# A change to a kernel

A Trainium2 kernel in Tile for eight cores. Each change is traced through the code before it is run; then its result is given, and at the end why.

## The inputs

From the reference program:

~~~python
kernel_name = 'mk_macaron_d1_jaxref_r8_5e8370'
_drawn_inputs = setup_float32
def setup_float32(seed: int=0):
    np.random.seed(seed)
    _w = jnp.asarray
    def _L0_attn_setup():
        import jax, jax.numpy as jnp
        import numpy as np
        B, T, D, H = (4, 256, 128, 16)
        E = D // H
        DH = D // 4
        key = jax.random.key(0)
        ks = jax.random.split(key, 9)
        s = D ** (-0.5)
        return {'x': jax.random.normal(ks[0], (B, T, D), jnp.float32), 'q_w': jax.random.normal(ks[1], (D, D), jnp.float32) * s, 'k_w': jax.random.normal(ks[2], (D, D), jnp.float32) * s, 'v_w': jax.random.normal(ks[3], (D, D), jnp.float32) * s, 'o_w': jax.random.normal(ks[4], (D, D), jnp.float32) * s, 'cs_w1': jax.random.normal(ks[5], (DH, D), jnp.float32) * s, 'cs_b1': jnp.zeros((DH,), jnp.float32), 'cs_w2': jax.random.normal(ks[6], (H, DH), jnp.float32) * DH ** (-0.5), 'cs_b2': jnp.zeros((H,), jnp.float32), 'decay_params': jax.random.normal(ks[7], (H, E), jnp.float32) + 3.0}
    _L0_attn_in = _L0_attn_setup()
    def _L0_ffn_setup():
        import jax, jax.numpy as jnp
        import numpy as np
        def _binarize(w):
            alpha = jax.lax.stop_gradient(jnp.mean(jnp.abs(w), axis=1, keepdims=True))
            bw = alpha * jnp.sign(w)
            return w + jax.lax.stop_gradient(bw - w)
        key = jax.random.key(0)
        k1, k2, k3, k4, k5 = jax.random.split(key, 5)
        D, H = (128, 512)
        x = jax.random.normal(k1, (64, 196, D), dtype=jnp.float32)
        w1 = jax.random.normal(k2, (H, D), dtype=jnp.float32) * 0.02
        b1 = jax.random.normal(k3, (H,), dtype=jnp.float32) * 0.02
        w2 = jax.random.normal(k4, (D, H), dtype=jnp.float32) * 0.02
        b2 = jax.random.normal(k5, (D,), dtype=jnp.float32) * 0.02
        return {'x': x, 'w1': w1, 'b1': b1, 'w2': w2, 'b2': b2}
    _L0_ffn_in = _L0_ffn_setup()
    _d = {'L0_attn_x': _L0_attn_in['x'], 'L0_attn_q_w': _L0_attn_in['q_w'], 'L0_attn_k_w': _L0_attn_in['k_w'], 'L0_attn_v_w': _L0_attn_in['v_w'], 'L0_attn_o_w': _L0_attn_in['o_w'], 'L0_attn_cs_w1': _L0_attn_in['cs_w1'], 'L0_attn_cs_b1': _L0_attn_in['cs_b1'], 'L0_attn_cs_w2': _L0_attn_in['cs_w2'], 'L0_attn_cs_b2': _L0_attn_in['cs_b2'], 'L0_attn_decay_params': _L0_attn_in['decay_params'], 'L0_ffn_w1': _L0_ffn_in['w1'], 'L0_ffn_b1': _L0_ffn_in['b1'], 'L0_ffn_w2': _L0_ffn_in['w2'], 'L0_ffn_b2': _L0_ffn_in['b2']}
    _x0 = _d['L0_attn_x']
    _d['L0_attn_x'] = jax.random.normal(jax.random.fold_in(jax.random.key(0), 1), (32, 256, 128), dtype=_x0.dtype)
    del _x0
    return _d
def setup_float32(seed=0):
    import zlib
    import numpy as np
    out = dict(_drawn_inputs(seed))
    spreads = {'L0_attn_cs_b1': (0.0, 0.419), 'L0_attn_cs_b2': (0.0, 0.1)}
    factors = {'L0_ffn_b1': 8.0, 'L0_ffn_b2': 4.233}
    for name, (base, spread) in spreads.items():
        noise = np.random.default_rng([zlib.crc32(name.encode()), seed]).standard_normal(out[name].shape)
        drawn = base * np.exp(spread * noise) if base else spread * noise
        out[name] = jnp.asarray(drawn.astype(out[name].dtype))
    for name, factor in factors.items():
        out[name] = (out[name] * factor).astype(out[name].dtype)
    return out
def setup_inputs():
    return {k: jnp.asarray(v).astype(jnp.bfloat16) for k, v in setup_float32(0).items()}
~~~

## The kernel

This version passes the check below.

~~~python
from concourse import bass, mybir
from concourse.libnrt import (
    CoreAddress,
    get_dma_mask_from_physical,
    logical_to_physical_core_id,
)
BF = mybir.dt.bfloat16
F32 = mybir.dt.float32
AF = mybir.ActivationFunctionType
OP = mybir.AluOpType
AX = mybir.AxisListType
ENG = mybir.EngineType
EPS = 1e-5
NB = 4
C = 128
D = 128
def input_shard_spec():
    return {"L0_attn_x": (("core_a", "core_b", "hbm"), None, None)}
def kernel(tc, ins, outs):
    nc = tc.nc
    ins = {n: a[:] if not isinstance(a, bass.AP) else a for n, a in ins.items()}
    x, out = ins["L0_attn_x"], outs[0]
    out = out if isinstance(out, bass.AP) else out[:]
    qw, kw, vw, ow = (ins[f"L0_attn_{n}_w"] for n in "qkvo")
    V, S, G, T = nc.vector, nc.scalar, nc.gpsimd, nc.tensor
    mm = T.matmul
    groups = [list(range(8))]
    def bc(ap, n, axis=1):
        shape = list(ap.shape)
        return ap.unsqueeze(axis).to_broadcast(shape[:axis] + [n] + shape[axis:])
    with (
        tc.sbuf_pool(name="const", bufs=1) as cp,
        tc.sbuf_pool(name="work", bufs=2) as wp,
        tc.psum_pool(name="big", bufs=2) as pb,
        tc.psum_pool(name="small", bufs=4) as ps,
        tc.tile_pool(name="dram", bufs=4, space=bass.MemoryType.DRAM) as dp,
    ):
        every = cp.tile([128, NB, 8, 2 * D], BF, name="every")
        with tc.collective(replica_groups=groups, shared_outs=[every[:]], sems=NB) as cc:
            xs = cp.tile([128, NB, 2, D], BF, name="xs")
            xv = x.rearrange("b (c r) d -> c b r d", r=2)
            w1s = cp.tile([128, 4, D], BF, name="w1s")
            w2s = cp.tile([128, 512], BF, name="w2s")
            aw = cp.tile([128, 4, D], BF, name="aw")
            c1 = cp.tile([32, D], BF, name="c1")
            c2 = cp.tile([16, 32], BF, name="c2")
            b1r = cp.tile([1, 512], BF, name="b1r")
            b2c = cp.tile([128, 1], BF, name="b2c")
            cb1 = cp.tile([32, 1], BF, name="cb1")
            cb2 = cp.tile([128, 1], BF, name="cb2")
            dec = cp.tile([128, 1], BF, name="dec")
            nc.sync.dma_start(out=xs[:, 0], in_=xv[:, 0])
            nc.scalar.dma_start(out=w1s[:], in_=ins["L0_ffn_w1"].rearrange("(p j) d -> p j d", j=4))
            nc.sync.dma_start(out=w2s[:], in_=ins["L0_ffn_w2"])
            nc.sync.dma_start(out=xs[:, 1:], in_=xv[:, 1:])
            nc.scalar.dma_start(out=b1r[:], in_=ins["L0_ffn_b1"].unsqueeze(0))
            nc.sync.dma_start(out=aw[:, 0], in_=qw)
            nc.scalar.dma_start(out=aw[:, 1], in_=kw)
            nc.sync.dma_start(out=aw[:, 2], in_=vw)
            nc.scalar.dma_start(out=b2c[:], in_=ins["L0_ffn_b2"].unsqueeze(1))
            nc.sync.dma_start(out=aw[:, 3], in_=ow)
            nc.sync.dma_start(out=c1[:], in_=ins["L0_attn_cs_w1"])
            nc.sync.dma_start(out=c2[:], in_=ins["L0_attn_cs_w2"])
            nc.sync.dma_start(out=cb1[:], in_=ins["L0_attn_cs_b1"].unsqueeze(1))
            nc.sync.dma_start(out=cb2[:], in_=bc(ins["L0_attn_cs_b2"], 8).unsqueeze(2))
            nc.sync.dma_start(out=dec[:], in_=ins["L0_attn_decay_params"].rearrange("h (e o) -> (h e) o", o=1))
            idt = cp.tile([128, 128], BF, name="idt")
            G.memset(idt[:], 0.0)
            G.affine_select(out=idt[:], in_=idt[:], compare_op=OP.not_equal, fill=1.0, base=0,
                            pattern=[[-1, 128]], channel_multiplier=1)
            nhalf = cp.tile([128, 8], F32, name="nhalf")
            G.memset(nhalf[:], -0.5)
            ones = cp.tile([1, 256], BF, name="ones")
            V.memset(ones[:], 1.0)
            beta = cp.tile([128, 1], F32, name="beta")
            V.memset(beta[:], (EPS / D) ** 0.5)
            cen = cp.tile([128, D + 1], BF, name="cen")
            V.tensor_scalar(cen[:, :D], idt[:], 1.0 / D, None, OP.subtract)
            V.memset(cen[:, D:], 1.0 / D)
            L2s, qEs, PEs = [], [], []
            for b in range(NB):
                L2 = cp.tile([128, C], F32, name=f"L2_{b}")
                qE = cp.tile([128, C], BF, name=f"qE_{b}")
                G.memset(L2[:, 0:1], 0.0)
                G.memset(qE[:, C - 1:], 0.0)
                L2s.append(L2)
                qEs.append(qE)
            for b in range(2):
                P_E = cp.tile([128, 8, C + 2], BF, name=f"PE_{b}")
                G.memset(P_E[:, :, 0:2], 0.0)
                PEs.append(P_E)
            a1 = cp.tile([128, 4], F32, name="a1")
            V.tensor_reduce(a1[:], w1s[:], AX.X, OP.add, apply_absolute_value=True)
            sg1 = cp.tile([128, 4, D], BF, name="sg1")
            S.sign(sg1[:], w1s[:])
            for j in range(4):
                V.tensor_scalar(sg1[:, j], sg1[:, j], a1[:, j:j + 1], 1.0 / D, OP.mult, OP.mult)
            W1T = cp.tile([128, 4, 128], BF, name="W1T")
            p = ps.tile([128, 512], F32, tag="sm", name="p")
            for j in range(4):
                mm(p[:, j * 128:(j + 1) * 128], sg1[:, j], idt[:], start=True, stop=True)
            S.copy(W1T[:].rearrange("p j h -> p (j h)"), p[:])
            a2 = cp.tile([128, 1], F32, name="a2")
            V.tensor_reduce(a2[:], w2s[:], AX.X, OP.add, apply_absolute_value=True)
            sg2 = cp.tile([128, 512], BF, name="sg2")
            S.sign(sg2[:], w2s[:])
            V.tensor_scalar(sg2[:], sg2[:], a2[:], 0.5 / 512, OP.mult, OP.mult)
            sg2v = sg2[:].rearrange("d (p j) -> d j p", j=4)
            W2A = cp.tile([128, 4, 130], BF, name="W2A")
            W2F = cp.tile([128, 4, 128], BF, name="W2F")
            for i in range(2):
                p = ps.tile([128, 512], F32, tag="sm", name="p")
                pv = p[:, :260].rearrange("p (j n) -> p j n", j=2)
                for j in range(2):
                    mm(pv[:, j, :129], sg2v[:, 2 * i + j], cen[:], start=True, stop=True)
                V.tensor_copy(W2A[:, 2 * i:2 * i + 2, :129], pv[:, :, :129])
            p = ps.tile([128, 512], F32, tag="sm", name="p")
            for j in range(4):
                mm(p[:, j * 128:(j + 1) * 128], sg2v[:, j], idt[:], start=True, stop=True)
            V.tensor_copy(W2F[:].rearrange("p j h -> p (j h)"), p[:])
            b2h = cp.tile([128, 1], BF, name="b2h")
            V.tensor_scalar(b2h[:], b2c[:], 0.5, None, OP.mult)
            b2A = cp.tile([1, 260], BF, name="b2A")
            p = ps.tile([128, 512], F32, tag="sm", name="p")
            mm(p[0:1, :129], b2h[:], cen[:], start=True, stop=True)
            mm(p[0:1, 130:258], b2h[:], idt[:], start=True, stop=True)
            V.tensor_copy(b2A[:, :129], p[0:1, :129])
            V.tensor_copy(b2A[:, 130:258], p[0:1, 130:258])
            b2F = b2A[:, 130:258]
            WT = cp.tile([128, 416], BF, name="WT")
            p = ps.tile([128, 512], F32, tag="sm", name="p")
            for j in range(3):
                mm(p[:, j * 128:(j + 1) * 128], aw[:, j], idt[:], start=True, stop=True)
            mm(p[:, 384:416], c1[:], idt[0:32, 0:32], start=True, stop=True)
            V.tensor_copy(WT[:], p[:, :416])
            c2T = cp.tile([32, 128], BF, name="c2T")
            BO = cp.tile([128, 128], BF, name="BO")
            E16 = cp.tile([16, 16, 8], BF, name="E16")
            V.tensor_copy(E16[:], bc(idt[0:16, 0:16], 8, 2))
            E16f = E16[:].rearrange("k h e -> k (h e)")
            p = ps.tile([128, 512], F32, tag="sm", name="p")
            mm(p[0:32, 0:128], c2[:], E16f, start=True, stop=True)
            mm(p[:, 128:256], E16f, E16f, start=True, stop=True)
            V.tensor_copy(c2T[:], p[0:32, 0:128])
            V.tensor_copy(BO[:], p[:, 128:256])
            owr = cp.tile([128, 8, 16, 8], BF, name="owr")
            G.tensor_copy(owr[:].rearrange("d f h e -> d f h e"),
                          aw[:, 3].rearrange("d (h f) -> d f h", f=8).unsqueeze(3).to_broadcast([128, 8, 16, 8]))
            OWA = cp.tile([128, 9, 130], BF, name="OWA")
            for i in range(3):
                p = ps.tile([128, 512], F32, tag="sm", name="p")
                pv = p[:, :390].rearrange("p (j n) -> p j n", j=3)
                for j in range(3):
                    f = 3 * i + j
                    w = owr[:, f].rearrange("d h e -> d (h e)") if f < 8 else aw[:, 3]
                    mm(pv[:, j, :129], w, cen[:], start=True, stop=True)
                V.tensor_copy(OWA[:, 3 * i:3 * i + 3, :129], pv[:, :, :129])
            la = cp.tile([128, 1], F32, name="la")
            lb = cp.tile([128, 1], F32, name="lb")
            S.activation(la[:], dec[:], AF.Tanh, scale=0.5)
            V.tensor_scalar(lb[:], la[:], 0.55, 0.55, OP.mult, OP.add)
            V.tensor_scalar(la[:], la[:], 0.05, 0.05, OP.mult, OP.add)
            cb2h = cp.tile([128, 1], F32, name="cb2h")
            V.tensor_scalar(cb2h[:], cb2[:], 0.5, None, OP.mult)
            cb1f = cp.tile([32, 1], F32, name="cb1f")
            V.tensor_copy(cb1f[:], cb1[:])
            def to_T(xn):
                p = ps.tile([128, 512], F32, tag="sm", name="p")
                for r in range(2):
                    mm(p[:, r * C:(r + 1) * C], xn[:, r], idt[:], start=True, stop=True)
                xT = wp.tile([128, 2 * C], BF, name="xT", bufs=3)
                S.copy(xT[:], p[:, :2 * C])
                return xT
            def ffn_in(xT):
                h = pb.tile([128, 4, 2 * C], F32, tag="big", name="h")
                g = wp.tile([128, 4, 2 * C], BF, name="g", bufs=2)
                b1v = b1r[:].rearrange("o (p j) -> o j p", j=4)
                for j in range(4):
                    mm(h[:, j], b1v[:, j], ones[:], start=True, stop=False)
                    mm(h[:, j], W1T[:, j], xT[:], start=False, stop=True)
                for i in range(2):
                    S.activation(g[:, 2 * i:2 * i + 2], h[:, 2 * i:2 * i + 2], AF.Gelu)
                return g
            def norm(p):
                xa = wp.tile([128, 2, 130], BF, name="xa", bufs=4)
                S.copy(xa[:, :, :129], p[:, :, :129])
                var = wp.tile([128, 2], F32, name="var", bufs=4)
                for r in range(2):
                    j = wp.tile([128, D], BF, name="junk")
                    S.activation(j[:], p[:, r, :D], AF.Square, scale=D ** -0.5, bias=beta[:],
                                 accum_out=var[:, r:r + 1])
                rs = wp.tile([128, 2], F32, name="rs", bufs=4)
                G.tensor_tensor(rs[:], var[:], nhalf[:, 0:2], OP.pow)
                xn = wp.tile([128, 2, D], BF, name="xn", bufs=3)
                for r in range(2):
                    V.tensor_scalar(xn[:, r], xa[:, r, :D], rs[:, r:r + 1], None, OP.mult)
                return xa, xn
            def stage_a(b):
                st = wp.tile([128, 2, 6], F32, name="st")
                mv = wp.tile([128, 2, 2], F32, name="mv")
                for r in range(2):
                    V.bn_stats(st[:, r], xs[:, b, r])
                    V.bn_aggr(mv[:, r], st[:, r])
                ve = wp.tile([128, 2], F32, name="ve")
                V.tensor_scalar(ve[:], mv[:, :, 1], EPS, None, OP.add)
                rs = wp.tile([128, 2], F32, name="rs0")
                G.tensor_tensor(rs[:], ve[:], nhalf[:, 0:2], OP.pow)
                xa = wp.tile([128, 2, 130], BF, name="xa0", bufs=3)
                xn = wp.tile([128, 2, D], BF, name="xn0")
                V.tensor_copy(xa[:, :, D], mv[:, :, 0])
                for r in range(2):
                    V.tensor_scalar(xa[:, r, :D], xs[:, b, r], mv[:, r, 0:1], None, OP.subtract)
                    V.tensor_scalar(xn[:, r], xs[:, b, r], mv[:, r, 0:1], rs[:, r:r + 1], OP.subtract, OP.mult)
                g = ffn_in(to_T(xn))
                p = ps.tile([128, 512], F32, tag="sm", name="p")
                pv = p[:, :260].rearrange("p (r n) -> p r n", r=2)
                for r in range(2):
                    mm(pv[:, r, :129], ones[:, :C], b2A[:, :129], start=True, stop=False)
                    mm(pv[:, r, :129], idt[:], xa[:, r, :129], start=False, stop=False)
                    for j in range(4):
                        mm(pv[:, r, :129], g[:, j, r * C:(r + 1) * C], W2A[:, j, :129], start=False, stop=j == 3)
                return norm(pv)
            def stage_b(b, x1, xn):
                xT = to_T(xn)
                p2 = ps.tile([128, 512], F32, tag="sm", name="p")
                mm(p2[:, 0:256], WT[:, 256:384], xT[:], start=True, stop=True)
                mm(p2[0:32, 256:512], WT[:, 384:416], xT[:], start=True, stop=True)
                p1 = ps.tile([128, 512], F32, tag="sm", name="p")
                for j in range(2):
                    mm(p1[:, j * 256:(j + 1) * 256], WT[:, j * 128:(j + 1) * 128], xT[:], start=True, stop=True)
                v = wp.tile([128, 2, C], BF, name="v", bufs=3)
                S.copy(v[:].rearrange("p r c -> p (r c)"), p2[:, 0:256])
                vd = dp.tile([128, 256], BF, name="vd")
                nc.sync.dma_start(out=vd[:], in_=v[:].rearrange("p r c -> p (r c)"))
                vb = wp.tile([128, 8, 2, C], BF, name="vb")
                nc.sync.dma_start(out=vb[:].rearrange("p f r c -> p (f r c)"),
                                  in_=bc(vd[:].rearrange("(h f) t -> h (f t)", f=8), 8))
                th1 = wp.tile([32, 256], BF, name="th1")
                S.activation(th1[:], p2[0:32, 256:512], AF.Tanh, bias=cb1f[:])
                qk = wp.tile([128, 2, 2, C], BF, name="qk")
                S.copy(qk[:].rearrange("p a r c -> p (a r c)"), p1[:])
                p3 = ps.tile([128, 512], F32, tag="sm", name="p")
                mm(p3[:, 0:256], c2T[:], th1[:], start=True, stop=True)
                lam = wp.tile([128, 2, C], F32, name="lam")
                lamf = lam[:].rearrange("p r c -> p (r c)")
                S.activation(lamf, p3[:, 0:256], AF.Tanh, scale=0.5, bias=cb2h[:])
                G.tensor_scalar(lamf, lamf, la[:], lb[:], OP.mult, OP.add)
                G.tensor_scalar(lamf, lamf, 0.9995, 0.0, OP.min, OP.max)
                L2, qE = L2s[b], qEs[b]
                qkd = wp.tile([128, C], BF, name="qkd")
                V.tensor_tensor(qkd[:], qk[:, 0, 0], qk[:, 1, 0], OP.mult)
                V.tensor_tensor(L2[:, 1:], lam[:, 0, 1:], lam[:, 1, 1:], OP.mult)
                V.tensor_tensor(qE[:, :C - 1], qk[:, 0, 0, 1:], lam[:, 0, 1:], OP.mult)
                V.tensor_tensor(qk[:, 1, 0], qk[:, 1, 0], lam[:, 1], OP.mult)
                kv = wp.tile([128, 8, 2, C], BF, name="kv")
                kvf = kv[:].rearrange("p f r c -> p f (r c)")
                V.tensor_tensor(kvf, vb[:].rearrange("p f r c -> p f (r c)"),
                                bc(qk[:, 1].rearrange("p r c -> p (r c)"), 8), OP.mult)
                U = pb.tile([128, 8, C], F32, tag="big", name="U")
                for i in range(2):
                    for r in range(2):
                        mm(U[:, 4 * i:4 * i + 4], idt[:], kv[:, 4 * i:4 * i + 4, r], start=r == 0, stop=r == 1)
                St = wp.tile([128, 8, C], BF, name="St")
                L8 = wp.tile([128, 8, C], F32, name="L8")
                G.tensor_copy(L8[:], bc(L2[:], 8))
                fl = "p f c -> p (f c)"
                V.tensor_tensor_scan(St[:].rearrange(fl), L8[:].rearrange(fl), U[:].rearrange(fl), 0.0, OP.mult, OP.add)
                P_E = PEs[b % 2]
                P_O = wp.tile([128, 8, C], BF, name="P_O")
                V.tensor_tensor(P_E[:, :, 2:], St[:], bc(qE[:], 8), OP.mult)
                V.tensor_tensor(P_O[:], St[:], bc(qk[:, 0, 1], 8), OP.mult)
                p4 = ps.tile([128, 512], F32, tag="sm", name="p")
                mm(p4[:, :C], BO[:], qkd[:], start=True, stop=True)
                yd = wp.tile([128, C], BF, name="yd")
                V.tensor_tensor(yd[:], p4[:, :C], v[:, 0], OP.mult)
                p5 = ps.tile([128, 512], F32, tag="sm", name="p")
                pv = p5[:, :260].rearrange("p (r n) -> p r n", r=2)
                mm(pv[:, 0, :129], idt[:], x1[:, 0, :129], start=True, stop=False)
                mm(pv[:, 0, :129], yd[:], OWA[:, 8, :129], start=False, stop=False)
                for f in range(8):
                    mm(pv[:, 0, :129], P_E[:, f, 1:C + 1], OWA[:, f, :129], start=False, stop=f == 7)
                mm(pv[:, 1, :129], idt[:], x1[:, 1, :129], start=True, stop=False)
                for f in range(8):
                    mm(pv[:, 1, :129], P_O[:, f], OWA[:, f, :129], start=False, stop=f == 7)
                return norm(pv)
            def stage_c(b, x2, xn):
                xf = wp.tile([128, 2, D], BF, name="xf")
                for r in range(2):
                    mf = wp.tile([128, 1], F32, name="mf", bufs=4)
                    G.tensor_copy(mf[:], x2[:, r, D:D + 1])
                    G.tensor_scalar(xf[:, r], x2[:, r, :D], mf[:], 0.0, OP.add, OP.add)
                g = ffn_in(to_T(xn))
                p = ps.tile([128, 512], F32, tag="sm", name="p")
                for r in range(2):
                    o = p[:, r * D:(r + 1) * D]
                    mm(o, ones[:, :C], b2F, start=True, stop=False)
                    mm(o, idt[:], xf[:, r], start=False, stop=False)
                    for j in range(4):
                        mm(o, g[:, j, r * C:(r + 1) * C], W2F[:, j], start=False, stop=j == 3)
                ob = cp.tile([128, 2 * D], BF, name=f"ob{b}")
                S.copy(ob[:], p[:, :2 * D])
                return ob
            ov = out.rearrange("(k b) (c r) d -> b c k (r d)", b=NB, r=2)
            n_in = []
            s1, s2, obs = {}, {}, {}
            for t in range(NB + 2):
                if t < NB:
                    s1[t] = stage_a(t)
                if 0 <= t - 1 < NB:
                    s2[t - 1] = stage_b(t - 1, *s1[t - 1])
                if 0 <= t - 2 < NB:
                    b = t - 2
                    obs[b] = stage_c(b, *s2[b])
                    nc.sync.dma_start(out=ov[b, :, 0], in_=obs[b][:])
                    for arm in tc.SwitchCoreId([ENG.Pool], n=128):
                        rank = arm.logical % 8
                        if rank == 0:
                            continue
                        home = logical_to_physical_core_id(arm.logical - rank, arm.node_id_4)
                        to = CoreAddress.from_physical(home)
                        mask = get_dma_mask_from_physical(int(arm) % 128, home)
                        cc.remote_dma(every[:, b, rank], obs[b][:], remote_sem=cc.sems[b],
                                      pid=to.pnc, routing_id=to.rid, dma_engine_mask=mask)
            for arm in tc.SwitchCoreId([ENG.Pool, ENG.SP], n=128):
                if arm.logical % 8:
                    continue
                n = sum(
                    get_dma_mask_from_physical(
                        logical_to_physical_core_id(arm.logical + r, arm.node_id_4), int(arm) % 128
                    ).bit_count()
                    for r in range(1, 8)
                )
                cc.wait_entry_barrier(synchronizes=[])
                for b in range(NB):
                    cc.wait_inc(cc.sems[b], n, acquire=[every[:, b]])
                    nc.sync.dma_start(out=ov[b, :, 1:], in_=every[:, b, 1:])
~~~

## The check

Each version is built for the chip and then run in the instruction-level simulator with its race detector on. The run must end, and the outputs must be finite and agree with the reference within bounds. A version can fail by a data race, a semaphore race, a deadlock, NaN or inf, wrong values, a read of memory that it has not written, or a refusal by the build. The simulator fills memory that was never written with NaN and refuses most reads of bytes that still belong to an earlier tile. Tile gives a tile its slot at its first write; tiles of one tag take their slots in the order in which the code first writes them, while other ready work may be reordered; a deadlock over slots is found when the kernel is built.

## Change 1, to the kernel above

~~~diff
--- before.py
+++ after.py
@@ -31,12 +31,14 @@
     with (
         tc.sbuf_pool(name="const", bufs=1) as cp,
         tc.sbuf_pool(name="work", bufs=2) as wp,
-        tc.psum_pool(name="big", bufs=2) as pb,
-        tc.psum_pool(name="small", bufs=4) as ps,
+        tc.psum_pool(name="bank", bufs=8) as ps,
         tc.tile_pool(name="dram", bufs=4, space=bass.MemoryType.DRAM) as dp,
     ):
+        def bank():
+            return ps.tile([128, 512], F32, tag="bank", name="bank")
         every = cp.tile([128, NB, 8, 2 * D], BF, name="every")
         with tc.collective(replica_groups=groups, shared_outs=[every[:]], sems=NB) as cc:
+            S.preload_act_table(AF.Gelu)
             xs = cp.tile([128, NB, 2, D], BF, name="xs")
             xv = x.rearrange("b (c r) d -> c b r d", r=2)
             w1s = cp.tile([128, 4, D], BF, name="w1s")
@@ -44,39 +46,45 @@
             aw = cp.tile([128, 4, D], BF, name="aw")
             c1 = cp.tile([32, D], BF, name="c1")
             c2 = cp.tile([16, 32], BF, name="c2")
-            b1r = cp.tile([1, 512], BF, name="b1r")
+            b1p = cp.tile([128, 512], BF, name="b1p")
             b2c = cp.tile([128, 1], BF, name="b2c")
             cb1 = cp.tile([32, 1], BF, name="cb1")
             cb2 = cp.tile([128, 1], BF, name="cb2")
             dec = cp.tile([128, 1], BF, name="dec")
+            wu = cp.tile([128, 512], BF, name="wu")
+            V.memset(wu[:], 0.0)
+            V.memset(b1p[:], 0.0)
             nc.sync.dma_start(out=xs[:, 0], in_=xv[:, 0])
             nc.scalar.dma_start(out=w1s[:], in_=ins["L0_ffn_w1"].rearrange("(p j) d -> p j d", j=4))
             nc.sync.dma_start(out=w2s[:], in_=ins["L0_ffn_w2"])
+            nc.scalar.dma_start(out=aw[:, 2], in_=vw)
             nc.sync.dma_start(out=xs[:, 1:], in_=xv[:, 1:])
-            nc.scalar.dma_start(out=b1r[:], in_=ins["L0_ffn_b1"].unsqueeze(0))
+            nc.scalar.dma_start(out=b1p[0:1, :], in_=ins["L0_ffn_b1"].unsqueeze(0))
             nc.sync.dma_start(out=aw[:, 0], in_=qw)
-            nc.scalar.dma_start(out=aw[:, 1], in_=kw)
-            nc.sync.dma_start(out=aw[:, 2], in_=vw)
-            nc.scalar.dma_start(out=b2c[:], in_=ins["L0_ffn_b2"].unsqueeze(1))
-            nc.sync.dma_start(out=aw[:, 3], in_=ow)
-            nc.sync.dma_start(out=c1[:], in_=ins["L0_attn_cs_w1"])
-            nc.sync.dma_start(out=c2[:], in_=ins["L0_attn_cs_w2"])
-            nc.sync.dma_start(out=cb1[:], in_=ins["L0_attn_cs_b1"].unsqueeze(1))
-            nc.sync.dma_start(out=cb2[:], in_=bc(ins["L0_attn_cs_b2"], 8).unsqueeze(2))
-            nc.sync.dma_start(out=dec[:], in_=ins["L0_attn_decay_params"].rearrange("h (e o) -> (h e) o", o=1))
+            nc.sync.dma_start(out=aw[:, 1], in_=kw)
             idt = cp.tile([128, 128], BF, name="idt")
             G.memset(idt[:], 0.0)
             G.affine_select(out=idt[:], in_=idt[:], compare_op=OP.not_equal, fill=1.0, base=0,
                             pattern=[[-1, 128]], channel_multiplier=1)
-            nhalf = cp.tile([128, 8], F32, name="nhalf")
+            nhalf = cp.tile([128, 2], F32, name="nhalf")
             G.memset(nhalf[:], -0.5)
-            ones = cp.tile([1, 256], BF, name="ones")
+            G.dma_start(out=b2c[:], in_=ins["L0_ffn_b2"].unsqueeze(1))
+            G.dma_start(out=c1[:], in_=ins["L0_attn_cs_w1"])
+            G.dma_start(out=c2[:], in_=ins["L0_attn_cs_w2"])
+            G.dma_start(out=cb1[:], in_=ins["L0_attn_cs_b1"].unsqueeze(1))
+            G.dma_start(out=cb2[:], in_=bc(ins["L0_attn_cs_b2"], 8).unsqueeze(2))
+            G.dma_start(out=dec[:], in_=ins["L0_attn_decay_params"].rearrange("h (e o) -> (h e) o", o=1))
+            G.dma_start(out=aw[:, 3], in_=ow)
+            p = bank()
+            for i in range(10):
+                mm(p[:], wu[:, 0:128], wu[:], start=True, stop=True)
+            ones = cp.tile([128, 256], BF, name="ones")
             V.memset(ones[:], 1.0)
             beta = cp.tile([128, 1], F32, name="beta")
             V.memset(beta[:], (EPS / D) ** 0.5)
             cen = cp.tile([128, D + 1], BF, name="cen")
+            V.memset(cen[:, D:], 1.0 / D)
             V.tensor_scalar(cen[:, :D], idt[:], 1.0 / D, None, OP.subtract)
-            V.memset(cen[:, D:], 1.0 / D)
             L2s, qEs, PEs = [], [], []
             for b in range(NB):
                 L2 = cp.tile([128, C], F32, name=f"L2_{b}")
@@ -89,97 +97,109 @@
                 P_E = cp.tile([128, 8, C + 2], BF, name=f"PE_{b}")
                 G.memset(P_E[:, :, 0:2], 0.0)
                 PEs.append(P_E)
-            a1 = cp.tile([128, 4], F32, name="a1")
-            V.tensor_reduce(a1[:], w1s[:], AX.X, OP.add, apply_absolute_value=True)
-            sg1 = cp.tile([128, 4, D], BF, name="sg1")
-            S.sign(sg1[:], w1s[:])
-            for j in range(4):
-                V.tensor_scalar(sg1[:, j], sg1[:, j], a1[:, j:j + 1], 1.0 / D, OP.mult, OP.mult)
+            b2A = cp.tile([128, 130], BF, name="b2A")
+            b2F = cp.tile([128, 128], BF, name="b2F")
+            V.memset(b2A[:], 0.0)
+            V.memset(b2F[:], 0.0)
             W1T = cp.tile([128, 4, 128], BF, name="W1T")
-            p = ps.tile([128, 512], F32, tag="sm", name="p")
-            for j in range(4):
-                mm(p[:, j * 128:(j + 1) * 128], sg1[:, j], idt[:], start=True, stop=True)
-            S.copy(W1T[:].rearrange("p j h -> p (j h)"), p[:])
-            a2 = cp.tile([128, 1], F32, name="a2")
-            V.tensor_reduce(a2[:], w2s[:], AX.X, OP.add, apply_absolute_value=True)
-            sg2 = cp.tile([128, 512], BF, name="sg2")
-            S.sign(sg2[:], w2s[:])
-            V.tensor_scalar(sg2[:], sg2[:], a2[:], 0.5 / 512, OP.mult, OP.mult)
-            sg2v = sg2[:].rearrange("d (p j) -> d j p", j=4)
+            def setup_w1():
+                a1 = cp.tile([128, 4], F32, name="a1")
+                V.tensor_reduce(a1[:], w1s[:], AX.X, OP.add, apply_absolute_value=True)
+                sg1 = cp.tile([128, 4, D], BF, name="sg1")
+                S.sign(sg1[:], w1s[:])
+                for j in range(4):
+                    V.tensor_scalar(sg1[:, j], sg1[:, j], a1[:, j:j + 1], 1.0 / D, OP.mult, OP.mult)
+                p = bank()
+                for j in range(4):
+                    mm(p[:, j * 128:(j + 1) * 128], sg1[:, j], idt[:], start=True, stop=True)
+                S.copy(W1T[:].rearrange("p j h -> p (j h)"), p[:])
             W2A = cp.tile([128, 4, 130], BF, name="W2A")
             W2F = cp.tile([128, 4, 128], BF, name="W2F")
-            for i in range(2):
-                p = ps.tile([128, 512], F32, tag="sm", name="p")
-                pv = p[:, :260].rearrange("p (j n) -> p j n", j=2)
-                for j in range(2):
-                    mm(pv[:, j, :129], sg2v[:, 2 * i + j], cen[:], start=True, stop=True)
-                V.tensor_copy(W2A[:, 2 * i:2 * i + 2, :129], pv[:, :, :129])
-            p = ps.tile([128, 512], F32, tag="sm", name="p")
-            for j in range(4):
-                mm(p[:, j * 128:(j + 1) * 128], sg2v[:, j], idt[:], start=True, stop=True)
-            V.tensor_copy(W2F[:].rearrange("p j h -> p (j h)"), p[:])
+            sg2 = cp.tile([128, 512], BF, name="sg2")
+            sg2v = sg2[:].rearrange("d (p j) -> d j p", j=4)
             b2h = cp.tile([128, 1], BF, name="b2h")
-            V.tensor_scalar(b2h[:], b2c[:], 0.5, None, OP.mult)
-            b2A = cp.tile([1, 260], BF, name="b2A")
-            p = ps.tile([128, 512], F32, tag="sm", name="p")
-            mm(p[0:1, :129], b2h[:], cen[:], start=True, stop=True)
-            mm(p[0:1, 130:258], b2h[:], idt[:], start=True, stop=True)
-            V.tensor_copy(b2A[:, :129], p[0:1, :129])
-            V.tensor_copy(b2A[:, 130:258], p[0:1, 130:258])
-            b2F = b2A[:, 130:258]
+            def setup_w2():
+                a2 = cp.tile([128, 1], F32, name="a2")
+                V.tensor_reduce(a2[:], w2s[:], AX.X, OP.add, apply_absolute_value=True)
+                S.sign(sg2[:], w2s[:])
+                V.tensor_scalar(sg2[:], sg2[:], a2[:], 0.5 / 512, OP.mult, OP.mult)
+                for i in range(2):
+                    p = bank()
+                    pv = p[:, :260].rearrange("p (j n) -> p j n", j=2)
+                    for j in range(2):
+                        mm(pv[:, j, :129], sg2v[:, 2 * i + j], cen[:], start=True, stop=True)
+                    V.tensor_copy(W2A[:, 2 * i:2 * i + 2, :129], pv[:, :, :129])
+                V.tensor_scalar(b2h[:], b2c[:], 0.5, None, OP.mult)
+                p = bank()
+                mm(p[0:1, :129], b2h[:], cen[:], start=True, stop=True)
+                mm(p[0:1, 130:258], b2h[:], idt[:], start=True, stop=True)
+                V.tensor_copy(b2A[0:1, :129], p[0:1, :129])
+                V.tensor_copy(b2F[0:1, :], p[0:1, 130:258])
+            def setup_w2f():
+                p = bank()
+                for j in range(4):
+                    mm(p[:, j * 128:(j + 1) * 128], sg2v[:, j], idt[:], start=True, stop=True)
+                S.copy(W2F[:].rearrange("p j h -> p (j h)"), p[:])
             WT = cp.tile([128, 416], BF, name="WT")
-            p = ps.tile([128, 512], F32, tag="sm", name="p")
-            for j in range(3):
-                mm(p[:, j * 128:(j + 1) * 128], aw[:, j], idt[:], start=True, stop=True)
-            mm(p[:, 384:416], c1[:], idt[0:32, 0:32], start=True, stop=True)
-            V.tensor_copy(WT[:], p[:, :416])
             c2T = cp.tile([32, 128], BF, name="c2T")
             BO = cp.tile([128, 128], BF, name="BO")
             E16 = cp.tile([16, 16, 8], BF, name="E16")
-            V.tensor_copy(E16[:], bc(idt[0:16, 0:16], 8, 2))
-            E16f = E16[:].rearrange("k h e -> k (h e)")
-            p = ps.tile([128, 512], F32, tag="sm", name="p")
-            mm(p[0:32, 0:128], c2[:], E16f, start=True, stop=True)
-            mm(p[:, 128:256], E16f, E16f, start=True, stop=True)
-            V.tensor_copy(c2T[:], p[0:32, 0:128])
-            V.tensor_copy(BO[:], p[:, 128:256])
-            owr = cp.tile([128, 8, 16, 8], BF, name="owr")
-            G.tensor_copy(owr[:].rearrange("d f h e -> d f h e"),
-                          aw[:, 3].rearrange("d (h f) -> d f h", f=8).unsqueeze(3).to_broadcast([128, 8, 16, 8]))
-            OWA = cp.tile([128, 9, 130], BF, name="OWA")
-            for i in range(3):
-                p = ps.tile([128, 512], F32, tag="sm", name="p")
-                pv = p[:, :390].rearrange("p (j n) -> p j n", j=3)
-                for j in range(3):
-                    f = 3 * i + j
-                    w = owr[:, f].rearrange("d h e -> d (h e)") if f < 8 else aw[:, 3]
-                    mm(pv[:, j, :129], w, cen[:], start=True, stop=True)
-                V.tensor_copy(OWA[:, 3 * i:3 * i + 3, :129], pv[:, :, :129])
+            wvr = cp.tile([128, 8, 16, 8], BF, name="wvr")
             la = cp.tile([128, 1], F32, name="la")
             lb = cp.tile([128, 1], F32, name="lb")
-            S.activation(la[:], dec[:], AF.Tanh, scale=0.5)
-            V.tensor_scalar(lb[:], la[:], 0.55, 0.55, OP.mult, OP.add)
-            V.tensor_scalar(la[:], la[:], 0.05, 0.05, OP.mult, OP.add)
             cb2h = cp.tile([128, 1], F32, name="cb2h")
-            V.tensor_scalar(cb2h[:], cb2[:], 0.5, None, OP.mult)
             cb1f = cp.tile([32, 1], F32, name="cb1f")
-            V.tensor_copy(cb1f[:], cb1[:])
+            def setup_attn():
+                p = bank()
+                for j in range(3):
+                    mm(p[:, j * 128:(j + 1) * 128], aw[:, j], idt[:], start=True, stop=True)
+                mm(p[:, 384:416], c1[:], idt[0:32, 0:32], start=True, stop=True)
+                S.copy(WT[:], p[:, :416])
+                G.tensor_copy(wvr[:], WT[:, 256:384].rearrange("d (h f) -> d f h", f=8)
+                              .unsqueeze(3).to_broadcast([128, 8, 16, 8]))
+                V.tensor_copy(E16[:], bc(idt[0:16, 0:16], 8, 2))
+                E16f = E16[:].rearrange("k h e -> k (h e)")
+                p = bank()
+                mm(p[0:32, 0:128], c2[:], E16f, start=True, stop=True)
+                mm(p[:, 128:256], E16f, E16f, start=True, stop=True)
+                V.tensor_copy(c2T[:], p[0:32, 0:128])
+                V.tensor_copy(BO[:], p[:, 128:256])
+                S.activation(la[:], dec[:], AF.Tanh, scale=0.5)
+                V.tensor_scalar(lb[:], la[:], 0.55, 0.55, OP.mult, OP.add)
+                V.tensor_scalar(la[:], la[:], 0.05, 0.05, OP.mult, OP.add)
+                V.tensor_scalar(cb2h[:], cb2[:], 0.5, None, OP.mult)
+                V.tensor_copy(cb1f[:], cb1[:])
+            owr = cp.tile([128, 8, 16, 8], BF, name="owr")
+            OWA = cp.tile([128, 9, 130], BF, name="OWA")
+            def setup_ow():
+                G.tensor_copy(owr[:], aw[:, 3].rearrange("d (h f) -> d f h", f=8)
+                              .unsqueeze(3).to_broadcast([128, 8, 16, 8]))
+                for i in range(3):
+                    p = bank()
+                    pv = p[:, :390].rearrange("p (j n) -> p j n", j=3)
+                    for j in range(3):
+                        f = 3 * i + j
+                        w = owr[:, f].rearrange("d h e -> d (h e)") if f < 8 else aw[:, 3]
+                        mm(pv[:, j, :129], w, cen[:], start=True, stop=True)
+                    S.copy(OWA[:, 3 * i:3 * i + 3, :129], pv[:, :, :129])
             def to_T(xn):
-                p = ps.tile([128, 512], F32, tag="sm", name="p")
+                p = bank()
                 for r in range(2):
                     mm(p[:, r * C:(r + 1) * C], xn[:, r], idt[:], start=True, stop=True)
                 xT = wp.tile([128, 2 * C], BF, name="xT", bufs=3)
                 S.copy(xT[:], p[:, :2 * C])
                 return xT
+            b1v = b1p[:].rearrange("o (p j) -> o j p", j=4)
             def ffn_in(xT):
-                h = pb.tile([128, 4, 2 * C], F32, tag="big", name="h")
                 g = wp.tile([128, 4, 2 * C], BF, name="g", bufs=2)
-                b1v = b1r[:].rearrange("o (p j) -> o j p", j=4)
-                for j in range(4):
-                    mm(h[:, j], b1v[:, j], ones[:], start=True, stop=False)
-                    mm(h[:, j], W1T[:, j], xT[:], start=False, stop=True)
                 for i in range(2):
-                    S.activation(g[:, 2 * i:2 * i + 2], h[:, 2 * i:2 * i + 2], AF.Gelu)
+                    h = bank()
+                    for k in range(2):
+                        j = 2 * i + k
+                        hk = h[:, k * 256:(k + 1) * 256]
+                        mm(hk, b1v[:, j], ones[:], start=True, stop=False)
+                        mm(hk, W1T[:, j], xT[:], start=False, stop=True)
+                    S.activation(g[:, 2 * i:2 * i + 2].rearrange("p j t -> p (j t)"), h[:], AF.Gelu)
                 return g
             def norm(p):
                 xa = wp.tile([128, 2, 130], BF, name="xa", bufs=4)
@@ -190,29 +210,33 @@
                     S.activation(j[:], p[:, r, :D], AF.Square, scale=D ** -0.5, bias=beta[:],
                                  accum_out=var[:, r:r + 1])
                 rs = wp.tile([128, 2], F32, name="rs", bufs=4)
-                G.tensor_tensor(rs[:], var[:], nhalf[:, 0:2], OP.pow)
+                G.tensor_tensor(rs[:], var[:], nhalf[:], OP.pow)
                 xn = wp.tile([128, 2, D], BF, name="xn", bufs=3)
                 for r in range(2):
                     V.tensor_scalar(xn[:, r], xa[:, r, :D], rs[:, r:r + 1], None, OP.mult)
                 return xa, xn
-            def stage_a(b):
+            def stage_a0(b):
                 st = wp.tile([128, 2, 6], F32, name="st")
                 mv = wp.tile([128, 2, 2], F32, name="mv")
                 for r in range(2):
                     V.bn_stats(st[:, r], xs[:, b, r])
+                for r in range(2):
                     V.bn_aggr(mv[:, r], st[:, r])
                 ve = wp.tile([128, 2], F32, name="ve")
                 V.tensor_scalar(ve[:], mv[:, :, 1], EPS, None, OP.add)
                 rs = wp.tile([128, 2], F32, name="rs0")
-                G.tensor_tensor(rs[:], ve[:], nhalf[:, 0:2], OP.pow)
-                xa = wp.tile([128, 2, 130], BF, name="xa0", bufs=3)
-                xn = wp.tile([128, 2, D], BF, name="xn0")
+                G.tensor_tensor(rs[:], ve[:], nhalf[:], OP.pow)
+                xa = wp.tile([128, 2, 130], BF, name="xa0", bufs=4)
+                xn = wp.tile([128, 2, D], BF, name="xn0", bufs=4)
+                for r in range(2):
+                    V.tensor_scalar(xa[:, r, :D], xs[:, b, r], mv[:, r, 0:1], None, OP.subtract)
                 V.tensor_copy(xa[:, :, D], mv[:, :, 0])
                 for r in range(2):
-                    V.tensor_scalar(xa[:, r, :D], xs[:, b, r], mv[:, r, 0:1], None, OP.subtract)
-                    V.tensor_scalar(xn[:, r], xs[:, b, r], mv[:, r, 0:1], rs[:, r:r + 1], OP.subtract, OP.mult)
+                    V.tensor_scalar(xn[:, r], xa[:, r, :D], rs[:, r:r + 1], None, OP.mult)
+                return xa, xn
+            def stage_a(xa, xn):
                 g = ffn_in(to_T(xn))
-                p = ps.tile([128, 512], F32, tag="sm", name="p")
+                p = bank()
                 pv = p[:, :260].rearrange("p (r n) -> p r n", r=2)
                 for r in range(2):
                     mm(pv[:, r, :129], ones[:, :C], b2A[:, :129], start=True, stop=False)
@@ -222,58 +246,74 @@
                 return norm(pv)
             def stage_b(b, x1, xn):
                 xT = to_T(xn)
-                p2 = ps.tile([128, 512], F32, tag="sm", name="p")
+                p2 = bank()
+                mm(p2[0:32, 256:512], WT[:, 384:416], xT[:], start=True, stop=True)
                 mm(p2[:, 0:256], WT[:, 256:384], xT[:], start=True, stop=True)
-                mm(p2[0:32, 256:512], WT[:, 384:416], xT[:], start=True, stop=True)
-                p1 = ps.tile([128, 512], F32, tag="sm", name="p")
+                p1 = bank()
                 for j in range(2):
                     mm(p1[:, j * 256:(j + 1) * 256], WT[:, j * 128:(j + 1) * 128], xT[:], start=True, stop=True)
+                th1 = wp.tile([32, 256], BF, name="th1")
+                S.activation(th1[:], p2[0:32, 256:512], AF.Tanh, bias=cb1f[:])
                 v = wp.tile([128, 2, C], BF, name="v", bufs=3)
                 S.copy(v[:].rearrange("p r c -> p (r c)"), p2[:, 0:256])
-                vd = dp.tile([128, 256], BF, name="vd")
-                nc.sync.dma_start(out=vd[:], in_=v[:].rearrange("p r c -> p (r c)"))
-                vb = wp.tile([128, 8, 2, C], BF, name="vb")
-                nc.sync.dma_start(out=vb[:].rearrange("p f r c -> p (f r c)"),
-                                  in_=bc(vd[:].rearrange("(h f) t -> h (f t)", f=8), 8))
-                th1 = wp.tile([32, 256], BF, name="th1")
-                S.activation(th1[:], p2[0:32, 256:512], AF.Tanh, bias=cb1f[:])
+                by_dma = b > 0
+                if by_dma:
+                    vd = dp.tile([128, 256], BF, name="vd")
+                    nc.sync.dma_start(out=vd[:], in_=v[:].rearrange("p r c -> p (r c)"))
+                    vb = wp.tile([128, 8, 2 * C], BF, name="vb")
+                    nc.sync.dma_start(out=vb[:].rearrange("p f t -> p (f t)"),
+                                      in_=bc(vd[:].rearrange("(h f) t -> h (f t)", f=8), 8))
+                p3 = bank()
+                mm(p3[:, 0:256], c2T[:], th1[:], start=True, stop=True)
                 qk = wp.tile([128, 2, 2, C], BF, name="qk")
                 S.copy(qk[:].rearrange("p a r c -> p (a r c)"), p1[:])
-                p3 = ps.tile([128, 512], F32, tag="sm", name="p")
-                mm(p3[:, 0:256], c2T[:], th1[:], start=True, stop=True)
                 lam = wp.tile([128, 2, C], F32, name="lam")
                 lamf = lam[:].rearrange("p r c -> p (r c)")
                 S.activation(lamf, p3[:, 0:256], AF.Tanh, scale=0.5, bias=cb2h[:])
-                G.tensor_scalar(lamf, lamf, la[:], lb[:], OP.mult, OP.add)
-                G.tensor_scalar(lamf, lamf, 0.9995, 0.0, OP.min, OP.max)
+                V.tensor_scalar(lamf, lamf, la[:], lb[:], OP.mult, OP.add)
+                V.tensor_scalar(lamf, lamf, 0.9995, 0.0, OP.min, OP.max)
                 L2, qE = L2s[b], qEs[b]
+                V.tensor_tensor(L2[:, 1:], lam[:, 0, 1:], lam[:, 1, 1:], OP.mult)
+                L4 = wp.tile([128, 4, C], F32, name="L4")
+                G.tensor_copy(L4[:], bc(L2[:], 4))
                 qkd = wp.tile([128, C], BF, name="qkd")
-                V.tensor_tensor(qkd[:], qk[:, 0, 0], qk[:, 1, 0], OP.mult)
-                V.tensor_tensor(L2[:, 1:], lam[:, 0, 1:], lam[:, 1, 1:], OP.mult)
-                V.tensor_tensor(qE[:, :C - 1], qk[:, 0, 0, 1:], lam[:, 0, 1:], OP.mult)
-                V.tensor_tensor(qk[:, 1, 0], qk[:, 1, 0], lam[:, 1], OP.mult)
-                kv = wp.tile([128, 8, 2, C], BF, name="kv")
-                kvf = kv[:].rearrange("p f r c -> p f (r c)")
-                V.tensor_tensor(kvf, vb[:].rearrange("p f r c -> p f (r c)"),
-                                bc(qk[:, 1].rearrange("p r c -> p (r c)"), 8), OP.mult)
-                U = pb.tile([128, 8, C], F32, tag="big", name="U")
-                for i in range(2):
-                    for r in range(2):
-                        mm(U[:, 4 * i:4 * i + 4], idt[:], kv[:, 4 * i:4 * i + 4, r], start=r == 0, stop=r == 1)
-                St = wp.tile([128, 8, C], BF, name="St")
-                L8 = wp.tile([128, 8, C], F32, name="L8")
-                G.tensor_copy(L8[:], bc(L2[:], 8))
+                G.tensor_tensor(qkd[:], qk[:, 0, 0], qk[:, 1, 0], OP.mult)
+                kE = wp.tile([128, 2, C], BF, name="kE")
+                V.tensor_tensor(kE[:, 0], qk[:, 1, 0], lam[:, 1], OP.mult)
+                V.tensor_copy(kE[:, 1], qk[:, 1, 1])
+                G.tensor_tensor(qE[:, :C - 1], qk[:, 0, 0, 1:], lam[:, 0, 1:], OP.mult)
+                kEf = kE[:].rearrange("p r c -> p (r c)")
                 fl = "p f c -> p (f c)"
-                V.tensor_tensor_scan(St[:].rearrange(fl), L8[:].rearrange(fl), U[:].rearrange(fl), 0.0, OP.mult, OP.add)
                 P_E = PEs[b % 2]
                 P_O = wp.tile([128, 8, C], BF, name="P_O")
-                V.tensor_tensor(P_E[:, :, 2:], St[:], bc(qE[:], 8), OP.mult)
-                V.tensor_tensor(P_O[:], St[:], bc(qk[:, 0, 1], 8), OP.mult)
-                p4 = ps.tile([128, 512], F32, tag="sm", name="p")
+                for i in range(2):
+                    fs = slice(4 * i, 4 * i + 4)
+                    kv = wp.tile([128, 4, 2, C], BF, name="kv", bufs=3)
+                    kvf = kv[:].rearrange("p f r c -> p f (r c)")
+                    if by_dma:
+                        V.tensor_tensor(kvf, vb[:, fs], bc(kEf, 4), OP.mult)
+                    else:
+                        for m in range(2):
+                            pb = bank()
+                            for k in range(2):
+                                mm(pb[:, k * 256:(k + 1) * 256],
+                                   wvr[:, 4 * i + 2 * m + k].rearrange("d h e -> d (h e)"), xT[:],
+                                   start=True, stop=True)
+                            V.tensor_tensor(kvf[:, 2 * m:2 * m + 2], pb[:].rearrange("p (f t) -> p f t", f=2),
+                                            bc(kEf, 2), OP.mult)
+                    U = bank()
+                    Uv = U[:].rearrange("p (f c) -> p f c", f=4)
+                    for r in range(2):
+                        mm(Uv, idt[:], kv[:, :, r], start=r == 0, stop=r == 1)
+                    St = wp.tile([128, 4, C], BF, name="St")
+                    V.tensor_tensor_scan(St[:].rearrange(fl), L4[:].rearrange(fl), U[:], 0.0, OP.mult, OP.add)
+                    V.tensor_tensor(P_E[:, fs, 2:], St[:], bc(qE[:], 4), OP.mult)
+                    V.tensor_tensor(P_O[:, fs], St[:], bc(qk[:, 0, 1], 4), OP.mult)
+                p4 = bank()
                 mm(p4[:, :C], BO[:], qkd[:], start=True, stop=True)
                 yd = wp.tile([128, C], BF, name="yd")
                 V.tensor_tensor(yd[:], p4[:, :C], v[:, 0], OP.mult)
-                p5 = ps.tile([128, 512], F32, tag="sm", name="p")
+                p5 = bank()
                 pv = p5[:, :260].rearrange("p (r n) -> p r n", r=2)
                 mm(pv[:, 0, :129], idt[:], x1[:, 0, :129], start=True, stop=False)
                 mm(pv[:, 0, :129], yd[:], OWA[:, 8, :129], start=False, stop=False)
@@ -286,14 +326,12 @@
             def stage_c(b, x2, xn):
                 xf = wp.tile([128, 2, D], BF, name="xf")
                 for r in range(2):
-                    mf = wp.tile([128, 1], F32, name="mf", bufs=4)
-                    G.tensor_copy(mf[:], x2[:, r, D:D + 1])
-                    G.tensor_scalar(xf[:, r], x2[:, r, :D], mf[:], 0.0, OP.add, OP.add)
+                    G.tensor_scalar(xf[:, r], x2[:, r, :D], x2[:, r, D:D + 1], 1.0, OP.add, OP.mult)
                 g = ffn_in(to_T(xn))
-                p = ps.tile([128, 512], F32, tag="sm", name="p")
+                p = bank()
                 for r in range(2):
                     o = p[:, r * D:(r + 1) * D]
-                    mm(o, ones[:, :C], b2F, start=True, stop=False)
+                    mm(o, ones[:, :C], b2F[:], start=True, stop=False)
                     mm(o, idt[:], xf[:, r], start=False, stop=False)
                     for j in range(4):
                         mm(o, g[:, j, r * C:(r + 1) * C], W2F[:, j], start=False, stop=j == 3)
@@ -301,26 +339,35 @@
                 S.copy(ob[:], p[:, :2 * D])
                 return ob
             ov = out.rearrange("(k b) (c r) d -> b c k (r d)", b=NB, r=2)
-            n_in = []
-            s1, s2, obs = {}, {}, {}
-            for t in range(NB + 2):
+            s0, s1, s2, obs = {}, {}, {}, {}
+            s0[0] = stage_a0(0)
+            setup_w1()
+            setup_w2()
+            s1[0] = stage_a(*s0[0])
+            setup_attn()
+            s0[1] = stage_a0(1)
+            s1[1] = stage_a(*s0[1])
+            setup_ow()
+            s2[0] = stage_b(0, *s1[0])
+            setup_w2f()
+            for t in range(2, NB + 2):
                 if t < NB:
-                    s1[t] = stage_a(t)
-                if 0 <= t - 1 < NB:
+                    s0[t] = stage_a0(t)
+                    s1[t] = stage_a(*s0[t])
+                if t - 1 < NB:
                     s2[t - 1] = stage_b(t - 1, *s1[t - 1])
-                if 0 <= t - 2 < NB:
-                    b = t - 2
-                    obs[b] = stage_c(b, *s2[b])
-                    nc.sync.dma_start(out=ov[b, :, 0], in_=obs[b][:])
-                    for arm in tc.SwitchCoreId([ENG.Pool], n=128):
-                        rank = arm.logical % 8
-                        if rank == 0:
-                            continue
-                        home = logical_to_physical_core_id(arm.logical - rank, arm.node_id_4)
-                        to = CoreAddress.from_physical(home)
-                        mask = get_dma_mask_from_physical(int(arm) % 128, home)
-                        cc.remote_dma(every[:, b, rank], obs[b][:], remote_sem=cc.sems[b],
-                                      pid=to.pnc, routing_id=to.rid, dma_engine_mask=mask)
+                b = t - 2
+                obs[b] = stage_c(b, *s2[b])
+                nc.sync.dma_start(out=ov[b, :, 0], in_=obs[b][:])
+                for arm in tc.SwitchCoreId([ENG.Pool], n=128):
+                    rank = arm.logical % 8
+                    if rank == 0:
+                        continue
+                    home = logical_to_physical_core_id(arm.logical - rank, arm.node_id_4)
+                    to = CoreAddress.from_physical(home)
+                    mask = get_dma_mask_from_physical(int(arm) % 128, home)
+                    cc.remote_dma(every[:, b, rank], obs[b][:], remote_sem=cc.sems[b],
+                                  pid=to.pnc, routing_id=to.rid, dma_engine_mask=mask)
             for arm in tc.SwitchCoreId([ENG.Pool, ENG.SP], n=128):
                 if arm.logical % 8:
                     continue
~~~

### Trace

1. The diff, in order.
 - Pools: `big` (2 × two banks) and `small` (4 banks) become one `bank` pool, 8 × `[128, 512]` F32. `S.preload_act_table(AF.Gelu)` is added.
 - Inputs: `b1r` becomes `b1p` [128,512], zeroed and then filled in row 0. New `wu`. Small loads move to the Pool queue. Ten warm-up matmuls write one bank.
 - Constants: `nhalf` is [128,2], `ones` has 128 rows, `b2A` and `b2F` are zero-padded to 128 rows.
 - Setup is split into `setup_w1`, `setup_w2`, `setup_w2f`, `setup_attn`, `setup_ow`. New `wvr`.
 - `ffn_in`: two one-bank `h` tiles. `stage_a0` is split off, and `xn` now comes from `xa`.
 - `stage_b`: `kE`, `L4`, halves of `kv`/`U`/`St`, and a matmul path for b = 0.
 - `stage_c`: a bf16 scalar pointer on Pool. The driver loop is reordered.

2. PSUM space. Each tile is 512 × 4 = 2048 bytes, one bank. Eight slots take all 16 KiB and no other PSUM pool remains. This fits exactly.

3. Can the single tag deadlock? First writes in `stage_b(0)` run: to_T, p2, p1, p3, pb0, pb1, U0, pb2, pb3, U1, p4, p5. The ninth, pb3, can take the slot of the to_T bank, which `S.copy(xT[:], ...)` has read. p2's readers are `th1` and `v`, both earlier than U1. p1 is read by the `qk` copy, p3 by the `lam` activation. No reader of an old bank depends on a later bank. The warm-up bank has no reader and is released after its tenth matmul. No cycle.

4. Padded biases. `V.memset(b1p[:], 0.0)` precedes the DMA into `b1p[0:1, :]`; they overlap, so Tile orders them. `mm(hk, b1v[:, j], ones[:], ...)` contracts 128 rows, of which 127 hold zero: the product is b1 as before. `b2A` and `b2F` are zeroed before `setup_w2` copies row 0 from `p[0:1, :129]` and `p[0:1, 130:258]`, each written by its own matmul. Column 129 of `b2A` is not read. Values agree.

5. Accumulation bits. The Trainium skill's PSUM page says a first matmul clears a whole bank's bits, not its data, on the quadrants written. In `h`, k=0 issues start then stop, and only then k=1 starts on columns 256:512. Nothing accumulates into columns 0:256 afterwards. `U` has one group of two matmuls over 512 columns. In p2, the 32-row group and the 128-row group are single matmuls. No partial sum is lost.

6. Who fills each setup product before its reader? Before the loop: `setup_w1` writes `W1T`, `setup_w2` writes `sg2`, `W2A`, `b2A`, `b2F`; then `stage_a`. `setup_attn` writes `WT`, `wvr`, `c2T`, `BO`, `la`, `lb`, `cb2h`, `cb1f` and `setup_ow` writes `OWA`, both before `stage_b(0)`. `setup_w2f` writes `W2F` before `stage_c(0)` at t=2. `sg2v` is a view of `sg2`, taken early but read later. Every read has its writer earlier in code.

7. Loop coverage. Before the loop: a 0, a 1, b 0. t=2: a 2, b 1, c 0. t=3: a 3, b 2, c 1. t=4: b 3, c 2. t=5: c 3. Four outputs and four remote sends per core remain, so the wait totals, whose lines are untouched, stay right.

8. Rotating SBUF slots. `xa` (4): a0, a1, b0, a2, then b1 takes a0, last read by p5 of `stage_b(0)`. a3 and b2 come in code after a1 is read in `stage_b(1)` and b0 in `stage_c(0)`. `xn` (3): a2 takes a0, read in `stage_b(0)`; b1 takes a1, read at the head of the same `stage_b(1)`; a3 takes b0, read in `stage_c(0)`. `xT` (3) of `stage_b(0)` is held through the pb matmuls; its slot returns three calls on, after those reads. All close by code order.

9. Does the b = 0 path give the same v? `WT[d, 256 + 8h + f]` goes to `wvr[d, f, h, e]` for every e. The matmul yields row (h e), column t: v of channel 8h+f. The DMA path's `"(h f) t -> h (f t)"` repeated over e puts the same there. f = 4i + 2m + k lands in `kvf[:, 2 * m:2 * m + 2]`: i=0 covers 0..3, i=1 covers 4..7. The multiply has one PSUM input, `pb`; the other is SBUF, as the PSUM page requires. Only a bf16 rounding is dropped.

10. Halved scan. `L2[:, 0:1]` is zero, so each f resets its own state; starting f=4 with initial 0.0 changes nothing. `L4` is [128,4,C], its flattening 512, matching `U[:]`. `P_E[:, fs, 2:]` for both values of i covers all 8, and columns 0:2 were zeroed. `qE` keeps its zero last column.

11. In-place removal. Formerly `qk[:, 1, 0]` was overwritten; now `kE[:, 0]` takes the product and `kE[:, 1]` the copy. `qkd` on Pool still reads the raw `qk`. No ordering hazard is added; the cross-engine reads are tracked by Tile. Pool operands `qk`, `lam`, `L2` are SBUF, so no Pool access to PSUM appears. `wvr` also reads SBUF `WT`.

12. `stage_a0`: `xn` = bf16(x − mean) × rs. One more bf16 rounding, of the order of those elsewhere.

13. `G.tensor_scalar(xf[:, r], x2[:, r, :D], x2[:, r, D:D + 1], 1.0, OP.add, OP.mult)`: is a bf16 pointer legal on Pool? The old `mf` was an F32 copy of the same bf16 value. The Trainium skill's VectorE page allows a scalar at its own dtype for the Vector engine; for Pool the skill does not say. Byte offsets 256 and 516 are multiples of 2. The arithmetic, (x + mean) × 1, equals the old one. The legality is left open, without a line that denies it.

14. Pool-queue loads: none transposes, so software descriptors suffice. Added SBUF per partition: `wvr` 2 KiB, `wu` 1 KiB, small others, while `L8` and the kv buffers shrink.

15. Weighing: every traced dependency, slot and bank closes. The riskiest new access is the b = 0 read of `pb` through `kvf`, closed by the `wvr` index map in step 9. The open point is the bf16 pointer on Pool in step 13, along with the table preload call, on which the Trainium skill does not say. The forecast is a pass, with a small share for a build refusal.

Verdict before the run: it passes the check (chance of passing: 77 in 100).

### Result

The version passed the check.

## Why change 1 passed

A near version read memory that it had not written, or went out of bounds:

~~~text
concourse.bass_interp.WorkerFailure: Worker process crashed during simulation: 1 (exit code 1), 2 (exit code 1), 3 (exit code 1), 4 (exit code 1), 5 (exit code 1), 6 (exit code 1), 7 (exit code 1), 8 (exit code 1)
Worker 1 raised RuntimeError: Attempt to read data for sbuf tensor OWA_203 (id: 51) accessed memory that's uninitialized
(The other workers' errors are in this exception's `raised`, and on stderr.)
~~~

From that version to this one:

~~~diff
--- before.py
+++ after.py
@@ -348,6 +348,6 @@
             s0[1] = stage_a0(1)
             s1[1] = stage_a(*s0[1])
+            setup_ow()
             s2[0] = stage_b(0, *s1[0])
-            setup_ow()
             setup_w2f()
             for t in range(2, NB + 2):
~~~

`OWA` is declared just above `setup_ow`, but its bytes come only from `S.copy(OWA[:, 3 * i:3 * i + 3, :129], pv[:, :, :129])` inside `setup_ow`. For i = 0, 1, 2 these copies fill all nine entries, columns 0 to 128. Calling the function, not defining it, places the writes.

`stage_b(0)` reads entry 8 in `mm(pv[:, 0, :129], yd[:], OWA[:, 8, :129], ...)`, then entries 0 to 7. This version calls `setup_ow()` just before `s2[0] = stage_b(0, *s1[0])`, so those reads depend on the copies.

The near version differs only in making that call after `stage_b(0)`. Its message names `OWA_203` as uninitialized. The read is likely the entry-8 matmul, the first use of `OWA` in the code; the message names no instruction. The rule comes from the code's order and Tile's tracking of earlier accesses: a read traced before any write has no producer to wait for, and the later write can only be held behind it.

The kernel before the change filled `OWA` inline before any stage ran. `W2F` may safely come after `stage_b(0)`, because its first reader is `stage_c(0)` at t = 2.

The trace in hindsight. The forecast was right. Step 6 decided it: it put both `setup_attn` and `setup_ow` before `stage_b(0)`, and `setup_w2f` before `stage_c(0)`, although step 15 named the `pb` read as the riskiest access instead.

Step 7 is false in "four remote sends per core": the arm with `if rank == 0: continue` sends nothing, so ranks 1 to 7 send four each, 28 in the group. The wait totals, summed over r = 1 to 7, are unaffected.

The pass settles that the build and simulator accept the bf16 pointer in Pool's `tensor_scalar` of step 13 and the `S.preload_act_table` call of step 15. It settles nothing about either on a chip.

To carry over. When inline setup becomes functions called between pipeline stages, check for each product, such as `OWA` or `W2F`, that the call stands before the first stage call that reads it.
